# A change to a kernel

A Trainium2 kernel in Tile for eight cores. Each change is traced through the code before it is run; then its result is given, and at the end why.

## The inputs

From the reference program:

~~~python
kernel_name = 'mk_seq_preln_d1_jaxref_r4_1f2186'
~~~

The reference program's inputs, by name, type and shape, before any split over the cores:

~~~text
L0_attn_x: bfloat16 [1, 4096, 512]
L0_attn_A_log: bfloat16 [512, 16]
L0_attn_D: bfloat16 [512]
L0_attn_x_proj_w: bfloat16 [160, 512]
L0_attn_dt_proj_w: bfloat16 [512, 128]
L0_attn_dt_proj_b: bfloat16 [512]
L0_ffn_router_logits: bfloat16 [512, 8]
L0_ffn_gating_einsum: bfloat16 [8, 2, 512, 512]
L0_ffn_linear: bfloat16 [8, 512, 512]
L0_ffn_per_expert_scale: bfloat16 [8]
L0_ffn_router_scale: bfloat16 [512]
~~~

## The kernel

This version passes the check below. Lines that stand in the diff are not repeated here, as marked.

~~~python
import concourse.tile as tile
import concourse.bass as bass
from concourse import mybir
# ... lines 4 to 15 stand in the diff
        "L0_ffn_gating_einsum": (MESH, None, None, None),
    }
def kernel(tc, ins, outs):
    nc = tc.nc
# ... lines 20 to 300 stand in the diff
~~~

## The check

Each version is built for the chip and then run in the instruction-level simulator with its race detector on. The run must end, and the outputs must be finite and agree with the reference within bounds. A version can fail by a data race, a semaphore race, a deadlock, NaN or inf, wrong values, a read of memory that it has not written, or a refusal by the build. The simulator fills memory that was never written with NaN and refuses most reads of bytes that still belong to an earlier tile. Tile gives a tile its slot at its first write; tiles of one tag take their slots in the order in which the code first writes them, while other ready work may be reordered; a deadlock over slots is found when the kernel is built. The race detector takes semaphore waits and drains, with what follows from them, as order. Queue order serves between TensorE's matmuls and transposes, except in the row-tile case below; on another engine it does not order a compute instruction's write after an earlier compute instruction's read, whatever the distance. It also counts as data races, when nothing orders them, two engines on one PSUM bank and 32-partition quadrant, reads included; two matmuls from different row tiles of one tiling mode into one bank and quadrant; and two Pool instructions in which different Q7 cores both read or both write the same 16 partitions, the cores being counted from each operand's start partition. A wait on an engine's compute instruction covers its earlier compute instructions. Most reads of SBUF or PSUM bytes last written under another tensor's name are refused, padding included.

## Change 1, to the kernel above

~~~diff
--- before.py
+++ after.py
@@ -4,12 +4,15 @@
 from concourse.kernels.custom_comms.mesh import tile_mesh_allgather_device, tile_mesh_alltoall_device
 F32 = mybir.dt.float32
 BF = mybir.dt.bfloat16
-I32 = mybir.dt.int32
 OP = mybir.AluOpType
 AF = mybir.ActivationFunctionType
 AX = mybir.AxisListType
+ET = mybir.EngineType
 G = [list(range(8))]
 MESH = ("core_a", "core_b", "hbm")
+CH = [128, 128, 128, 128]
+NC = len(CH)
+BASE = [8 * sum(CH[:c]) for c in range(NC)]
 def input_shard_spec():
     return {
         "L0_attn_A_log": (MESH, None),
@@ -20,281 +23,443 @@
     x = ins["L0_attn_x"]
     out = outs[0]
     pid = nc.sync.partition_id()
-    with tc.sbuf_pool(name="w", bufs=1) as W, tc.sbuf_pool(name="per", bufs=1) as S:
-        pro_cm = tc.sbuf_pool(name="pro", bufs=1)
-        P = pro_cm.__enter__()
-        nhalf = S.tile([128, 1], F32, name="nhalf")
+    dld = [nc.dram_tensor(f"dld{c}", [64, 8, n], F32) for c, n in enumerate(CH)]
+    bcd = [nc.dram_tensor(f"bcd{c}", [32, 8, n], F32) for c, n in enumerate(CH)]
+    ogd = [nc.dram_tensor(f"ogd{c}", [n, 8, 512], BF) for c, n in enumerate(CH)]
+    with tc.sbuf_pool(name="w", bufs=1) as W, tc.sbuf_pool(name="sc", bufs=2) as A:
+        early_cm = tc.sbuf_pool(name="early", bufs=1)
+        E = early_cm.__enter__()
+        xb = W.tile([128, NC, 512], BF, name="xb")
+        wx = E.tile([128, 512], BF, name="wx")
+        wbc = E.tile([32, 512], BF, name="wbc")
+        wdt = E.tile([128, 4, 128], BF, name="wdt")
+        brow = W.tile([1, 8, 2, 64], BF, name="brow")
+        gl = E.tile([128, 8, 512], BF, name="gl")
+        dbc = W.tile([128, 512], BF, name="dbc")
+        alog = E.tile([8, 128], BF, name="alog")
+        rw = E.tile([128, 4, 8], BF, name="rw")
+        rs = E.tile([4, 128], BF, name="rs")
+        pes = W.tile([128, 8], BF, name="pes")
+        def ldx(c):
+            n = CH[c]
+            nc.sync.dma_start(out=xb[0:n, c, :], in_=x[0, bass.ds(pid * n + BASE[c], n), :])
+        nc.scalar.dma_start(out=wx[:], in_=ins["L0_attn_x_proj_w"][0:128, :])
+        nc.scalar.dma_start(out=wdt[:], in_=ins["L0_attn_dt_proj_w"].rearrange("(a p) r -> p a r", p=128))
+        ldx(0)
+        nc.sync.dma_start(out=wbc[:], in_=ins["L0_attn_x_proj_w"][128:160, :])
+        for k in range(2):
+            nc.sync.dma_start(out=brow[:, :, k, :], in_=ins["L0_attn_dt_proj_b"].rearrange("(o s d) -> o s d", o=1, s=8))
+        nc.sync.dma_start(out=gl[:], in_=ins["L0_ffn_gating_einsum"][0].rearrange("g (a p) f -> p (g a) f", p=128))
+        nc.sync.dma_start(out=alog[:], in_=ins["L0_attn_A_log"].rearrange("(j d) n -> j (d n)", j=8))
+        nc.sync.dma_start(out=dbc[:], in_=ins["L0_attn_D"][:].partition_broadcast(128))
+        for c in range(1, NC):
+            ldx(c)
+        nc.sync.dma_start(out=rw[:], in_=ins["L0_ffn_router_logits"].rearrange("(a p) e -> p a e", p=128))
+        nc.sync.dma_start(out=rs[:], in_=ins["L0_ffn_router_scale"].rearrange("(a p) -> a p", p=128))
+        nc.sync.dma_start(out=pes[:], in_=ins["L0_ffn_per_expert_scale"][:].partition_broadcast(128))
+        nhalf = W.tile([128, 1], F32, name="nhalf")
+        idb = W.tile([128, 128], BF, name="idb")
+        idf = W.tile([128, 128], F32, name="idf")
+        seld = W.tile([128, 8, 128], BF, name="seld")
+        idd = W.tile([128, 2, 128], BF, name="idd")
+        sel32 = W.tile([128, 4, 32], F32, name="sel32")
+        ones = W.tile([1, 128], BF, name="ones")
         nc.vector.memset(nhalf[:], -0.5)
-        def rsqrt(o, i, eps):
-            nc.vector.tensor_scalar(o, i, eps, None, OP.add)
-            nc.gpsimd.tensor_tensor(o, o, nhalf[:], OP.pow)
-        xb = P.tile([128, 4, 512], BF, name="xb")
-        for q in range(4):
-            nc.sync.dma_start(out=xb[:, q, :], in_=x[0, bass.ds(pid * 128 + q * 1024, 128), :])
-        wx = P.tile([128, 512], BF, name="wx")
-        wbc = P.tile([64, 512], BF, name="wbc")
-        wdt = P.tile([128, 4, 128], BF, name="wdt")
-        nc.scalar.dma_start(out=wx[:], in_=ins["L0_attn_x_proj_w"][0:128, :])
-        nc.scalar.dma_start(out=wbc[0:32, :], in_=ins["L0_attn_x_proj_w"][128:160, :])
-        nc.scalar.dma_start(out=wbc[32:64, :], in_=ins["L0_attn_x_proj_w"][128:160, :])
-        nc.scalar.dma_start(out=wdt[:], in_=ins["L0_attn_dt_proj_w"].rearrange("(a p) r -> p a r", p=128))
-        alog = P.tile([8, 128], BF, name="alog")
-        nc.scalar.dma_start(out=alog[:], in_=ins["L0_attn_A_log"].rearrange("(j d) n -> j (d n)", j=8))
-        bt = P.tile([8, 2, 64], BF, name="bt")
-        for k in range(2):
-            nc.scalar.dma_start(out=bt[:, k, :], in_=ins["L0_attn_dt_proj_b"].rearrange("(s d) -> s d", s=8))
-        gl = P.tile([128, 8, 512], BF, name="gl")
-        nc.sync.dma_start(out=gl[:], in_=ins["L0_ffn_gating_einsum"][0].rearrange("g (a p) f -> p (g a) f", p=128))
-        rw = P.tile([128, 4, 8], BF, name="rw")
-        nc.scalar.dma_start(out=rw[:], in_=ins["L0_ffn_router_logits"].rearrange("(a p) e -> p a e", p=128))
-        rs = P.tile([4, 128], BF, name="rs")
-        nc.scalar.dma_start(out=rs[:], in_=ins["L0_ffn_router_scale"].rearrange("(a p) -> a p", p=128))
-        dbc = P.tile([128, 512], BF, name="dbc")
-        nc.scalar.dma_start(out=dbc[:], in_=ins["L0_attn_D"][:].partition_broadcast(128))
-        pes = S.tile([128, 8], BF, name="pes")
-        nc.scalar.dma_start(out=pes[:], in_=ins["L0_ffn_per_expert_scale"][:].partition_broadcast(128))
-        lin = W.tile([128, 8, 4, 512], BF, name="lin")
-        for e in range(8):
-            nc.sync.dma_start(out=lin[:, e], in_=ins["L0_ffn_linear"][e].rearrange("(a p) f -> p a f", p=128))
-        idb = S.tile([128, 128], BF, name="idb")
-        idf = S.tile([128, 128], F32, name="idf")
-        seld = S.tile([128, 8, 128], BF, name="seld")
-        selb = S.tile([64, 2, 128], BF, name="selb")
-        idd = P.tile([128, 2, 128], BF, name="idd")
-        sel8 = S.tile([128, 8], F32, name="sel8")
-        if True:
-            C = P
-            it = C.tile([128, 128], F32, name="it")
-            t1 = C.tile([128, 1024], BF, name="t1")
-            kw = dict(allow_small_or_imprecise_dtypes=True)
-            nc.gpsimd.iota(it[:, 0:128], pattern=[[-1, 128]], base=0, channel_multiplier=1, **kw)
-            nc.vector.tensor_scalar(idf[:], it[:, 0:128], 0.0, None, OP.is_equal)
-            nc.vector.tensor_copy(idb[:], idf[:])
-            it2 = C.tile([128, 2, 2, 64], F32, name="it2")
-            nc.gpsimd.iota(it2[:], pattern=[[-64, 2], [0, 2], [-1, 64]], base=0, channel_multiplier=1, **kw)
-            nc.vector.tensor_scalar(idd[:], it2[:].rearrange("p a b c -> p a (b c)"), 0.0, None, OP.is_equal)
-            it3 = C.tile([128, 8, 8, 16], BF, name="it3")
+        nc.vector.memset(ones[:], 1.0)
+        kw = dict(allow_small_or_imprecise_dtypes=True)
+        it = E.tile([128, 128], F32, name="it")
+        nc.gpsimd.iota(it[:], pattern=[[-1, 128]], base=0, channel_multiplier=1, **kw)
+        nc.vector.tensor_scalar(idf[:], it[:], 0.0, None, OP.is_equal)
+        nc.vector.tensor_copy(idb[:], idf[:])
+        it2 = E.tile([128, 2, 2, 64], F32, name="it2")
+        nc.gpsimd.iota(it2[:], pattern=[[-64, 2], [0, 2], [-1, 64]], base=0, channel_multiplier=1, **kw)
+        nc.vector.tensor_scalar(idd[:], it2[:].rearrange("p a b c -> p a (b c)"), 0.0, None, OP.is_equal)
+        def consts():
+            t1 = E.tile([128, 1024], BF, name="t1")
+            it3 = E.tile([128, 8, 8, 16], BF, name="it3")
             nc.gpsimd.iota(it3[:], pattern=[[-8, 8], [-1, 8], [0, 16]], base=0, channel_multiplier=1, **kw)
             i3 = it3[:].rearrange("p a b c -> p (a b c)")
-            sd = seld[:].rearrange("p a b -> p (a b)")
             nc.vector.tensor_scalar(t1[:], i3, 0.0, None, OP.is_equal)
-            nc.vector.scalar_tensor_tensor(sd, i3, 64.0, t1[:], OP.is_equal, OP.add)
-            it4 = C.tile([64, 2, 8, 16], F32, name="it4")
-            nc.gpsimd.iota(it4[:], pattern=[[-16, 2], [0, 8], [-1, 16]], base=0, channel_multiplier=1, **kw)
-            i4 = it4[:].rearrange("p a b c -> p (a b c)")
-            nc.vector.tensor_scalar(t1[0:64, 0:256], i4, 0.0, None, OP.is_equal)
-            nc.vector.scalar_tensor_tensor(selb[:].rearrange("p a b -> p (a b)"), i4, 32.0, t1[0:64, 0:256], OP.is_equal, OP.add)
-            it5 = C.tile([128, 8], F32, name="it5")
-            nc.gpsimd.iota(it5[:], pattern=[[-16, 8]], base=0, channel_multiplier=1, **kw)
-            nc.vector.tensor_scalar(t1[:, 0:8], it5[:], 0.0, None, OP.is_ge)
-            nc.vector.scalar_tensor_tensor(sel8[:], it5[:], 15.0, t1[:, 0:8], OP.is_le, OP.mult)
-        wxT = P.tile([128, 4, 128], BF, name="wxT")
-        wbcT = P.tile([128, 4, 64], BF, name="wbcT")
-        wdtT = P.tile([128, 8, 2, 64], BF, name="wdtT")
-        asc = S.tile([128, 8], F32, name="asc")
-        bias = P.tile([128, 8], F32, name="bias")
-        rwf = S.tile([128, 4, 8], F32, name="rwf")
+            nc.vector.scalar_tensor_tensor(seld[:].rearrange("p a b -> p (a b)"), i3, 64.0, t1[:], OP.is_equal, OP.add)
+            it5 = E.tile([128, 4, 32], F32, name="it5")
+            t2 = E.tile([128, 128], F32, name="t2")
+            nc.gpsimd.iota(it5[:], pattern=[[128, 4], [-16, 32]], base=0, channel_multiplier=1, **kw)
+            i5 = it5[:].rearrange("p a b -> p (a b)")
+            nc.vector.tensor_scalar(t2[:], i5, 0.0, None, OP.is_ge)
+            nc.vector.scalar_tensor_tensor(sel32[:].rearrange("p a b -> p (a b)"), i5, 15.0, t2[:], OP.is_le, OP.mult)
+        wxT = W.tile([128, 4, 128], BF, name="wxT")
+        wbcT = W.tile([128, 4, 32], BF, name="wbcT")
+        wdtT = W.tile([128, 8, 2, 64], BF, name="wdtT")
+        asc = W.tile([128, 8], F32, name="asc")
+        rwf = W.tile([128, 4, 8], F32, name="rwf")
         wg = W.tile([128, 8, 4, 1024], BF, name="wg")
-        xd = S.tile([128, 4, 512], F32, name="xd")
-        recd = S.tile([128, 8, 512], BF, name="recd")
-        recu = S.tile([128, 8, 512], BF, name="recu")
-        recb = S.tile([64, 8, 512], BF, name="recb")
-        with tc.psum_pool(name="pps", bufs=1) as PP:
-            uh = P.tile([128, 4, 512], BF, name="uh")
-            ul = P.tile([128, 4, 512], BF, name="ul")
-            for q in range(4):
-                st = P.tile([128, 6], F32, name="st", bufs=4)
-                mv = P.tile([128, 2], F32, name="mv", bufs=4)
-                rstd = P.tile([128, 1], F32, name="rstd", bufs=4)
-                nc.vector.bn_stats(st[:], xb[:, q, :])
-                nc.vector.bn_aggr(mv[:], st[:])
-                rsqrt(rstd[:], mv[:, 1:2], 1e-5)
-                u = P.tile([128, 512], F32, name="u", bufs=2)
-                nc.vector.tensor_scalar(u[:], xb[:, q, :], mv[:, 0:1], rstd[:], OP.subtract, OP.mult)
-                nc.scalar.copy(uh[:, q, :], u[:])
-                nc.vector.tensor_sub(ul[:, q, :], u[:], uh[:, q, :])
-                nc.gpsimd.tensor_mul(xd[:, q, :], u[:], dbc[:])
-                nc.gpsimd.tensor_add(xd[:, q, :], xd[:, q, :], xb[:, q, :])
-            tp = PP.tile([128, 4, 128], BF, name="tp", bufs=2)
-            for a in range(4):
-                nc.tensor.transpose(tp[:, a, :], wx[:, a * 128:(a + 1) * 128], idb[:])
-            nc.scalar.copy(wxT[:], tp[:])
-            tp = PP.tile([128, 4, 128], BF, name="tp", bufs=2)
-            for a in range(4):
-                nc.tensor.transpose(tp[:, a, 0:64], wbc[:, a * 128:(a + 1) * 128], idb[0:64, 0:64])
-            nc.scalar.copy(wbcT[:], tp[:, :, 0:64])
-            tp = PP.tile([128, 4, 128], BF, name="tp", bufs=2)
-            for a in range(4):
-                nc.tensor.transpose(tp[:, a, :], wdt[:, a, :], idb[:])
-            for k in range(2):
-                nc.scalar.copy(wdtT[:, :, k, :], tp[:].rearrange("p a (s d) -> p (a s) d", s=2))
-            sm = PP.tile([128, 128], BF, name="sm")
-            nc.tensor.transpose(sm[:, 0:8], alog[:], idb[0:8, 0:8])
-            nc.tensor.transpose(sm[:, 16:24], bt[:].rearrange("p a b -> p (a b)"), idb[0:8, 0:8])
-            nc.tensor.transpose(sm[:, 32:36], rs[:], idb[0:4, 0:4])
-            nc.scalar.activation(asc[:], sm[:, 0:8], AF.Exp)
-            nc.vector.tensor_scalar(asc[:], asc[:], -1.0, None, OP.mult)
-            nc.vector.tensor_copy(bias[:], sm[:, 16:24])
-            rsT = P.tile([128, 4], F32, name="rsT")
-            nc.vector.tensor_scalar(rsT[:], sm[:, 32:36], float(512.0 ** -0.5), None, OP.mult)
-            for a in range(4):
-                nc.vector.tensor_scalar(rwf[:, a, :], rw[:, a, :], rsT[:, a:a + 1], None, OP.mult)
-            uT = P.tile([128, 4, 2, 512], BF, name="uT")
-            for a in range(4):
-                tpu = PP.tile([128, 2, 512], BF, name="tpu", bufs=2)
+        hlast = W.tile([128, 8], F32, name="hlast")
+        with tc.psum_pool(name="qps", bufs=1) as Q:
+            def bank(tag, shape, dt=F32):
+                return Q.tile(shape, dt, name=tag, bufs=2)
+            xds, recus, BCs = {}, {}, {}
+            def prologue(c):
+                n = CH[c]
+                st = A.tile([128, 6], F32, name="st")
+                mv = A.tile([128, 2], F32, name="mv")
+                rstd = A.tile([128, 1], F32, name="rstd")
+                xc = xb[0:n, c, :]
+                nc.vector.bn_stats(st[0:n], xc)
+                nc.vector.bn_aggr(mv[0:n], st[0:n])
+                nc.vector.tensor_scalar(rstd[0:n], mv[0:n, 1:2], 1e-5, None, OP.add)
+                nc.gpsimd.tensor_tensor(rstd[0:n], rstd[0:n], nhalf[0:n], OP.pow)
+                yield
+                u = A.tile([128, 512], F32, name="u", bufs=1)
+                uh = A.tile([128, 512], BF, name="uh", bufs=1)
+                ul = A.tile([128, 512], BF, name="ul", bufs=1)
+                nc.vector.tensor_scalar(u[0:n], xc, mv[0:n, 0:1], rstd[0:n], OP.subtract, OP.mult)
+                nc.scalar.copy(uh[0:n], u[0:n])
+                nc.vector.tensor_sub(ul[0:n], u[0:n], uh[0:n])
+                yield
+                uT = A.tile([128, 4, 2, n], BF, name="uT", bufs=1)
                 for k, src in enumerate((uh, ul)):
-                    for q in range(4):
-                        nc.tensor.transpose(tpu[:, k, q * 128:(q + 1) * 128], src[:, q, a * 128:(a + 1) * 128], idb[:])
-                nc.vector.tensor_copy(uT[:, a], tpu[:])
-            ps_r = PP.tile([128, 512], F32, name="psa", bufs=2)
-            ps_b = PP.tile([128, 512], F32, name="psa", bufs=2)
-            for a in range(4):
+                    tp = bank("gp", [128, 4, n], BF)
+                    for a in range(4):
+                        nc.tensor.transpose(tp[:, a, :], src[0:n, a * 128:(a + 1) * 128], idb[0:n, 0:n])
+                    if k:
+                        nc.vector.tensor_copy(uT[:, :, k, :], tp[:])
+                    else:
+                        nc.scalar.copy(uT[:, :, k, :], tp[:])
+                yield
+                ps_r = bank("up", [128, n])
+                ps_b = bank("up", [32, n])
+                for dst, w in ((ps_r, wxT), (ps_b, wbcT)):
+                    for k in range(2):
+                        for a in range(4):
+                            nc.tensor.matmul(dst[:], w[:, a, :], uT[:, a, k, :], start=(a + k == 0), stop=(a + k == 4))
+                drh = A.tile([128, n], BF, name="drh", bufs=1)
+                drl = A.tile([128, n], BF, name="drl", bufs=1)
+                nc.scalar.copy(drh[:], ps_r[:])
+                nc.vector.tensor_sub(drl[:], ps_r[:], drh[:])
+                paybc = A.tile([32, n], F32, name="paybc", bufs=1)
+                nc.scalar.copy(paybc[:], ps_b[:])
+                yield
+                sp = A.tile([128, 8, n], F32, name="sp", bufs=1)
+                payu = A.tile([128, 8, n], BF, name="payu", bufs=1)
+                for hf in range(2):
+                    ps = bank("gp", [128, 4, n])
+                    for i in range(4):
+                        s = 4 * hf + i
+                        nc.tensor.matmul(ps[:, i, :], brow[:, s].rearrange("p a b -> p (a b)"), ones[:, 0:n], start=True, stop=False)
+                        lw = wdtT[:, s].rearrange("p a b -> p (a b)")
+                        nc.tensor.matmul(ps[:, i, :], lw, drh[:], start=False, stop=False)
+                        nc.tensor.matmul(ps[:, i, :], lw, drl[:], start=False, stop=True)
+                    nc.scalar.activation(sp[:, 4 * hf:4 * hf + 4, :], ps[:], AF.Softplus)
+                for hf in range(2):
+                    pu = bank("up", [128, 4, n])
+                    for i in range(4):
+                        s = 4 * hf + i
+                        for k in range(2):
+                            nc.tensor.matmul(pu[:, i, :], idd[:, s % 2, :], uT[:, s // 2, k, :], start=(k == 0), stop=(k == 1))
+                    sl = slice(4 * hf, 4 * hf + 4)
+                    nc.vector.tensor_mul(payu[0:64, sl, :], sp[0:64, sl, :], pu[0:64])
+                    nc.vector.tensor_mul(sp[64:128, sl, :], sp[64:128, sl, :], pu[64:128])
+                tile_mesh_alltoall_device(tc, dld[c][:], sp[0:64], replica_groups=G)
+                yield
+                nc.scalar.copy(payu[64:128], sp[64:128])
+                nc.vector.tensor_sub(payu[64:128], sp[64:128], payu[64:128])
+                recu = A.tile([128, 8, n], BF, name="recu")
+                tile_mesh_allgather_device(tc, bcd[c][:], paybc[:], "R p f -> S p R f", replica_groups=G)
+                tile_mesh_alltoall_device(tc, recu[:], payu[:], replica_groups=G)
+                recus[c] = recu
+                yield
+                xd = A.tile([128, 512], F32, name="xd")
+                nc.gpsimd.tensor_mul(xd[0:n], u[0:n], dbc[0:n])
+                nc.gpsimd.tensor_add(xd[0:n], xd[0:n], xc)
+                xds[c] = xd
+                yield
+            def ldbc(c):
+                T = 8 * CH[c]
+                r = []
                 for k in range(2):
-                    nc.tensor.matmul(ps_r[:], wxT[:, a, :], uT[:, a, k, :], start=(a + k == 0), stop=(a + k == 4))
-            for a in range(4):
+                    t = A.tile([128, T], F32, name="Bq" if k == 0 else "Cq")
+                    nc.sync.dma_start(out=t[:], in_=bcd[c][16 * k:16 * k + 16].rearrange("p r t -> p (r t)").unsqueeze(0).broadcast_to([8, 16, T]))
+                    r.append(t)
+                BCs[c] = r
+            def wprep():
+                tp = bank("gp", [128, 4, 128], BF)
+                for a in range(4):
+                    nc.tensor.transpose(tp[:, a, :], wx[:, a * 128:(a + 1) * 128], idb[:])
+                nc.scalar.copy(wxT[:], tp[:])
+                tp = bank("gp", [128, 4, 128], BF)
+                for a in range(4):
+                    nc.tensor.transpose(tp[:, a, :], wdt[:, a, :], idb[:])
                 for k in range(2):
-                    nc.tensor.matmul(ps_b[0:64, :], wbcT[:, a, :], uT[:, a, k, :], start=(a + k == 0), stop=(a + k == 4))
-            drh = P.tile([128, 512], BF, name="drh")
-            drl = P.tile([128, 512], BF, name="drl")
-            nc.scalar.copy(drh[:], ps_r[:])
-            nc.vector.tensor_sub(drl[:], ps_r[:], drh[:])
-            paybc = P.tile([64, 512], BF, name="paybc")
-            nc.scalar.copy(paybc[:], ps_b[0:64, :])
-            nc.vector.tensor_sub(paybc[32:64, :], ps_b[32:64, :], paybc[32:64, :])
-            payd = P.tile([128, 8, 512], BF, name="payd", tag="pay", bufs=2)
-            payu = P.tile([128, 8, 512], BF, name="payu", tag="pay", bufs=2)
-            for s in range(8):
-                delta = P.tile([128, 512], F32, name="delta", bufs=2)
-                duf = P.tile([128, 512], F32, name="duf", bufs=2)
-                ps = PP.tile([128, 512], F32, name="psa", bufs=2)
-                lw = wdtT[:, s].rearrange("p a b -> p (a b)")
-                nc.tensor.matmul(ps[:], lw, drh[:], start=True, stop=False)
-                nc.tensor.matmul(ps[:], lw, drl[:], start=False, stop=True)
-                nc.scalar.activation(delta[:], ps[:], AF.Softplus, bias=bias[:, s:s + 1])
-                nc.scalar.copy(payd[:, s, :], delta[:])
-                nc.gpsimd.tensor_sub(payd[64:128, s, :], delta[64:128, :], payd[64:128, s, :])
-                pu = PP.tile([128, 512], F32, name="pu", bufs=1)
-                for k in range(2):
-                    nc.tensor.matmul(pu[:], idd[:, s % 2, :], uT[:, s // 2, k, :], start=(k == 0), stop=(k == 1))
-                nc.vector.tensor_mul(duf[:], delta[:], pu[:])
-                nc.vector.tensor_copy(payu[:, s, :], duf[:])
-                nc.vector.tensor_sub(payu[64:128, s, :], duf[64:128, :], payu[64:128, s, :])
-            tile_mesh_alltoall_device(tc, recd[:], payd[:], replica_groups=G)
-            tile_mesh_alltoall_device(tc, recu[:], payu[:], replica_groups=G)
-            tile_mesh_allgather_device(tc, recb[:], paybc[:], "R p f -> S p R f", replica_groups=G)
-            wgT = P.tile([128, 4, 1024], BF, name="wgT", tag="pay", bufs=2)
-            for a in range(4):
-                tpu = PP.tile([128, 2, 512], BF, name="tpu", bufs=2)
+                    nc.vector.tensor_copy(wdtT[:, :, k, :], tp[:].rearrange("p a (s d) -> p (a s) d", s=2))
+                tp = bank("up", [128, 4, 32], BF)
+                for a in range(4):
+                    nc.tensor.transpose(tp[:, a, :], wbc[:, a * 128:(a + 1) * 128], idb[0:32, 0:32])
+                nc.scalar.copy(wbcT[:], tp[:])
+            def wprep2():
+                sm = bank("up", [128, 64], BF)
+                nc.tensor.transpose(sm[:, 0:8], alog[:], idb[0:8, 0:8])
+                nc.tensor.transpose(sm[:, 32:36], rs[:], idb[0:4, 0:4])
+                nc.scalar.activation(asc[:], sm[:, 0:8], AF.Exp)
+                nc.vector.tensor_scalar(asc[:], asc[:], -1.0, None, OP.mult)
+                rsT = E.tile([128, 4], F32, name="rsT")
+                nc.vector.tensor_scalar(rsT[:], sm[:, 32:36], float(512.0 ** -0.5), None, OP.mult)
+                for a in range(4):
+                    nc.vector.tensor_scalar(rwf[:, a, :], rw[:, a, :], rsT[:, a:a + 1], None, OP.mult)
+            wgT = E.tile([128, 4, 1024], BF, name="wgT")
+            def wgate(a):
+                tpu = Q.tile([128, 2, 512], BF, name="du")
                 for m in range(8):
                     nc.tensor.transpose(tpu[:, m // 4, (m % 4) * 128:(m % 4 + 1) * 128], gl[:, m, a * 128:(a + 1) * 128], idb[:])
                 nc.vector.tensor_copy(wgT[:, a, :], tpu[:].rearrange("p a b -> p (a b)"))
-            tile_mesh_allgather_device(tc, wg[:].rearrange("p r a h -> p r (a h)"), wgT[:].rearrange("p a h -> p (a h)"),
-                                       "R p f -> S p R f", replica_groups=G)
-        pro_cm.__exit__(None, None, None)
-        with tc.sbuf_pool(name="sc", bufs=2) as A, tc.psum_pool(name="qps", bufs=1) as Q:
-            hlast = S.tile([128, 8], F32, name="hlast")
-            yrs = {}
-            def scan(q):
-                Bq = A.tile([128, 1024], F32, name="Bq", bufs=1)
-                Cq = A.tile([128, 1024], F32, name="Cq", bufs=1)
-                for k, dst in enumerate((Bq, Cq)):
-                    for g in range(2):
-                        ps = Q.tile([128, 512], F32, name="dl", bufs=2)
-                        nc.tensor.matmul(ps[:], selb[:, k, :], recb[:, 4 * g:4 * g + 4, q * 128:(q + 1) * 128], start=True, stop=True)
-                        nc.scalar.copy(dst[:, g * 512:(g + 1) * 512], ps[:])
-                yps = Q.tile([128, 8, 64], F32, name="yps", bufs=1)
-                for j in range(8):
-                    dA = A.tile([128, 1024], F32, name="dA")
-                    du = Q.tile([128, 1024], F32, name="du", bufs=1)
-                    for g in range(2):
-                        ps = Q.tile([128, 512], F32, name="dl", bufs=2)
-                        nc.tensor.matmul(ps[:], seld[:, j, :], recd[:, 4 * g:4 * g + 4, q * 128:(q + 1) * 128], start=True, stop=True)
-                        nc.scalar.activation(dA[:, g * 512:(g + 1) * 512], ps[:], AF.Exp, scale=asc[:, j:j + 1])
-                        nc.tensor.matmul(du[:, g * 512:(g + 1) * 512], seld[:, j, :], recu[:, 4 * g:4 * g + 4, q * 128:(q + 1) * 128], start=True, stop=True)
-                    dbu = A.tile([128, 1024], F32, name="dbu")
-                    nc.vector.tensor_mul(dbu[:], du[:], Bq[:])
-                    h = A.tile([128, 1024], F32, name="h")
-                    nc.vector.tensor_tensor_scan(h[:], dA[:], dbu[:], 0.0 if q == 0 else hlast[:, j:j + 1], OP.mult, OP.add)
-                    nc.gpsimd.tensor_copy(hlast[:, j:j + 1], h[:, 1023:1024])
-                    nc.gpsimd.tensor_mul(h[:], h[:], Cq[:])
-                    for b in range(8):
-                        nc.tensor.matmul(yps[:, b, j * 8:(j + 1) * 8], h[:, b * 128:(b + 1) * 128], sel8[:], start=True, stop=True, skip_group_check=True)
-                ysb = A.tile([128, 8, 64], F32, name="ysb", bufs=1)
-                nc.scalar.copy(ysb[:], yps[:])
-                yr = A.tile([128, 8, 64], F32, name="yr")
-                tile_mesh_alltoall_device(tc, yr[:], ysb[:], replica_groups=G)
-                yrs[q] = yr
-            def moe(q):
-                yr = yrs[q]
+                tile_mesh_allgather_device(tc, wg[:, :, a, :], wgT[:, a, :], "R p f -> S p R f", replica_groups=G, stream="w")
+            steps = [(c, j) for c in range(NC) for j in range(8)]
+            X, Y, DU, yps, yrs = {}, {}, {}, {}, {}
+            def ld(s):
+                if s >= len(steps):
+                    return
+                c, j = steps[s]
+                T = 8 * CH[c]
+                if j == 0:
+                    ldbc(c)
+                X[s] = A.tile([128, T], F32, name="X", bufs=5)
+                nc.sync.dma_start(out=X[s][:], in_=dld[c][8 * j:8 * j + 8].rearrange("p r t -> p (r t)").unsqueeze(1).broadcast_to([8, 16, T]))
+            def duB(s):
+                if s >= len(steps):
+                    return
+                c, j = steps[s]
+                n = CH[c]
+                DU[s] = Q.tile([128, 8 * n], F32, name="du")
+                for g in range(2):
+                    nc.tensor.matmul(DU[s][:, g * 4 * n:(g + 1) * 4 * n], seld[:, j, :], recus[c][:, 4 * g:4 * g + 4, :], start=True, stop=True)
+            def ex(s):
+                if s >= len(steps):
+                    return
+                c, j = steps[s]
+                nc.scalar.activation(X[s][:], X[s][:], AF.Exp, scale=asc[:, j:j + 1])
+            def db(s):
+                if s >= len(steps):
+                    return
+                c, j = steps[s]
+                Y[s] = A.tile([128, 8 * CH[c]], F32, name="Y", bufs=3)
+                nc.vector.tensor_mul(Y[s][:], DU[s][:], BCs[c][0][:])
+            def sc(s):
+                c, j = steps[s]
+                T = 8 * CH[c]
+                nc.vector.tensor_tensor_scan(Y[s][:], X[s][:], Y[s][:], 0.0 if c == 0 else hlast[:, j:j + 1], OP.mult, OP.add)
+                if c < NC - 1:
+                    nc.scalar.copy(hlast[:, j:j + 1], Y[s][:, T - 1:T])
+            def pm(s):
+                c, j = steps[s]
+                nc.gpsimd.tensor_mul(X[s][:], Y[s][:], BCs[c][1][:])
+            def ns(s):
+                if s < 0:
+                    return
+                c, j = steps[s]
+                n = CH[c]
+                if j == 0:
+                    yps[c] = Q.tile([128, 2, 2 * n], F32, name="y")
+                for g in range(4):
+                    nc.tensor.matmul(yps[c][32 * g:32 * g + 32, j // 4, :], sel32[:, j % 4, :], X[s][:, g * 2 * n:(g + 1) * 2 * n],
+                                     start=(j % 4 == 0), stop=(j % 4 == 3), tile_position=(0, 32 * g), skip_group_check=True)
+            M = {}
+            def post(c):
+                n = CH[c]
+                ysb = A.tile([128, 2, 2 * n], F32, name="u2T", bufs=1)
+                nc.scalar.copy(ysb[:], yps[c][:])
+                yT = bank("gp", [128, 2, 2, 128])
+                for jh in range(2):
+                    for tb in range(2):
+                        nc.tensor.transpose(yT[0:n, jh, tb, :], ysb[:, jh, tb * n:(tb + 1) * n], idf[:])
+                yt = A.tile([128, 8, 64], F32, name="yt", bufs=1)
+                for jh in range(2):
+                    nc.scalar.copy(yt[0:n, :, jh * 32:(jh + 1) * 32].rearrange("p (g t) c -> p t g c", t=2),
+                                   yT[0:n, jh].rearrange("p t (g c) -> p t g c", g=4))
+                yr = A.tile([128, 8, 64], F32, name="yr", bufs=1)
+                tile_mesh_alltoall_device(tc, yr[0:n], yt[0:n], replica_groups=G)
+                yield
+                yield
                 x1 = A.tile([128, 512], F32, name="x1")
-                nc.vector.tensor_add(x1[:], yr[:].rearrange("p a b -> p (a b)"), xd[:, q, :])
                 st = A.tile([128, 6], F32, name="st")
                 mv = A.tile([128, 2], F32, name="mv")
                 rstd = A.tile([128, 1], F32, name="rstd")
                 r2 = A.tile([128, 1], F32, name="r2")
-                nc.vector.bn_stats(st[:], x1[:])
-                nc.vector.bn_aggr(mv[:], st[:])
-                rsqrt(rstd[:], mv[:, 1:2], 1e-5)
-                nc.vector.tensor_mul(r2[:], mv[:, 1:2], rstd[:])
-                nc.vector.tensor_mul(r2[:], r2[:], rstd[:])
-                rsqrt(r2[:], r2[:], 1e-6)
-                u2 = A.tile([128, 512], F32, name="u2", bufs=1)
-                nc.vector.tensor_scalar(u2[:], x1[:], mv[:, 0:1], rstd[:], OP.subtract, OP.mult)
-                tps = Q.tile([128, 4, 128], F32, name="mp", bufs=3)
-                for a in range(4):
-                    nc.tensor.transpose(tps[:, a, :], u2[:, a * 128:(a + 1) * 128], idf[:])
-                u2T = A.tile([128, 4, 128], F32, name="u2T", bufs=1)
-                u2b = A.tile([128, 4, 128], BF, name="u2b")
+                nc.vector.tensor_add(x1[0:n], yr[0:n].rearrange("p a b -> p (a b)"), xds[c][0:n])
+                nc.vector.bn_stats(st[0:n], x1[0:n])
+                nc.vector.bn_aggr(mv[0:n], st[0:n])
+                nc.vector.tensor_scalar(rstd[0:n], mv[0:n, 1:2], 1e-5, None, OP.add)
+                nc.gpsimd.tensor_tensor(rstd[0:n], rstd[0:n], nhalf[0:n], OP.pow)
+                yield
+                u2 = A.tile([128, 512], F32, name="u", bufs=1)
+                nc.vector.tensor_scalar(u2[0:n], x1[0:n], mv[0:n, 0:1], rstd[0:n], OP.subtract, OP.mult)
+                nc.vector.tensor_mul(r2[0:n], mv[0:n, 1:2], rstd[0:n])
+                nc.vector.tensor_mul(r2[0:n], r2[0:n], rstd[0:n])
+                nc.vector.tensor_scalar(r2[0:n], r2[0:n], 1e-6, None, OP.add)
+                nc.gpsimd.tensor_tensor(r2[0:n], r2[0:n], nhalf[0:n], OP.pow)
+                tps = bank("gp", [128, 4, n])
+                for a in range(4):
+                    nc.tensor.transpose(tps[:, a, :], u2[0:n, a * 128:(a + 1) * 128], idf[0:n, 0:n])
+                u2T = A.tile([128, 4, n], F32, name="u2T", bufs=1)
+                u2b = A.tile([128, 4, n], BF, name="u2b")
                 nc.scalar.copy(u2T[:], tps[:])
-                nc.vector.tensor_copy(u2b[:], u2T[:])
-                lps = Q.tile([128, 8], F32, name="mp", bufs=3)
-                for a in range(4):
-                    nc.tensor.matmul(lps[:], u2T[:, a, :], rwf[:, a, :], start=(a == 0), stop=(a == 3))
+                nc.scalar.copy(u2b[:], tps[:])
+                yield
+                lps = bank("up", [128, 8])
+                for a in range(4):
+                    nc.tensor.matmul(lps[0:n], u2T[:, a, :], rwf[:, a, :], start=(a == 0), stop=(a == 3))
                 lg = A.tile([128, 16], F32, name="lg")
                 mx = A.tile([128, 8], F32, name="mx")
                 nm = A.tile([128, 1], F32, name="nm")
                 rep = A.tile([128, 16], F32, name="rep")
-                ex = A.tile([128, 8], F32, name="ex")
+                exx = A.tile([128, 8], F32, name="exx")
                 wt = A.tile([128, 8], F32, name="wt")
                 sm = A.tile([128, 1], F32, name="sm")
-                nc.vector.memset(lg[:, 8:16], -3e38)
-                nc.vector.tensor_scalar(lg[:, 0:8], lps[:], r2[:], None, OP.mult)
-                nc.vector.max(mx[:], lg[:, 0:8])
-                nc.vector.tensor_scalar(nm[:], mx[:, 0:1], -1.0, None, OP.mult)
-                nc.vector.memset(mx[:, 2:8], -3e38)
-                nc.vector.match_replace(rep[:], mx[:], lg[:], 3e38)
-                nc.scalar.activation(ex[:], lg[:, 0:8], AF.Exp, bias=nm[:])
-                nc.vector.tensor_tensor(wt[:], rep[:, 0:8], lg[:, 0:8], OP.not_equal)
-                nc.vector.tensor_mul(wt[:], wt[:], ex[:])
-                nc.vector.reduce_sum(sm[:], wt[:], axis=AX.X)
-                nc.vector.reciprocal(sm[:], sm[:])
-                nc.vector.scalar_tensor_tensor(wt[:], wt[:], sm[:], pes[:], OP.mult, OP.mult)
-                for e in range(8):
-                    gp = Q.tile([128, 4, 128], F32, name="mp", bufs=3)
-                    up = Q.tile([128, 4, 128], F32, name="mp", bufs=3)
-                    for k, dst in enumerate((gp, up)):
-                        for m in range(4):
-                            for a in range(4):
-                                c = k * 512 + m * 128
-                                nc.tensor.matmul(dst[:, m, :], wg[:, e, a, c:c + 128], u2b[:, a, :], start=(a == 0), stop=(a == 3))
-                    ge = A.tile([128, 512], BF, name="ge")
-                    ac = A.tile([128, 4, 128], BF, name="ac")
-                    nc.scalar.activation(ge[:], gp[:].rearrange("p a b -> p (a b)"), AF.Gelu_apprx_tanh)
-                    nc.vector.tensor_mul(ac[:].rearrange("p a b -> p (a b)"), up[:].rearrange("p a b -> p (a b)"), ge[:])
-                    op = Q.tile([128, 512], F32, name="mp", bufs=3)
-                    for m in range(4):
-                        nc.tensor.matmul(op[:], ac[:, m, :], lin[:, e, m, :], start=(m == 0), stop=(m == 3))
-                    nc.vector.scalar_tensor_tensor(x1[:], op[:], wt[:, e:e + 1], x1[:], OP.mult, OP.add)
-                ob = A.tile([128, 512], BF, name="ob")
-                nc.vector.tensor_copy(ob[:], x1[:])
-                og = A.tile([128, 8, 512], BF, name="og", bufs=1)
-                tile_mesh_allgather_device(tc, og[:], ob[:], "R p f -> S p R f", replica_groups=G)
-                nc.sync.dma_start(out=out[0, q * 1024:(q + 1) * 1024, :].rearrange("(r p) f -> p r f", p=128), in_=og[:])
-            scan(0)
-            scan(1)
-            moe(0)
-            scan(2)
-            moe(1)
-            scan(3)
-            moe(2)
-            moe(3)
+                nc.vector.memset(lg[0:n, 8:16], -3e38)
+                nc.vector.tensor_scalar(lg[0:n, 0:8], lps[0:n], r2[0:n], None, OP.mult)
+                nc.vector.max(mx[0:n], lg[0:n, 0:8])
+                nc.vector.tensor_scalar(nm[0:n], mx[0:n, 0:1], -1.0, None, OP.mult)
+                nc.vector.memset(mx[0:n, 2:8], -3e38)
+                nc.vector.match_replace(rep[0:n], mx[0:n], lg[0:n], 3e38)
+                nc.scalar.activation(exx[0:n], lg[0:n, 0:8], AF.Exp, bias=nm[0:n])
+                nc.vector.tensor_tensor(wt[0:n], rep[0:n, 0:8], lg[0:n, 0:8], OP.not_equal)
+                nc.vector.tensor_mul(wt[0:n], wt[0:n], exx[0:n])
+                nc.vector.reduce_sum(sm[0:n], wt[0:n], axis=AX.X)
+                nc.vector.reciprocal(sm[0:n], sm[0:n])
+                nc.vector.scalar_tensor_tensor(wt[0:n], wt[0:n], sm[0:n], pes[0:n], OP.mult, OP.mult)
+                wtp = bank("up", [8, n])
+                nc.tensor.transpose(wtp[:], wt[0:n], idf[0:n, 0:n])
+                wT = A.tile([8, n], BF, name="wT", bufs=1)
+                nc.vector.tensor_copy(wT[:], wtp[:])
+                wb = A.tile([128, 8, n], BF, name="wb")
+                for hf in range(2):
+                    wbp = bank("up", [128, 4, n])
+                    for i in range(4):
+                        e = 4 * hf + i
+                        nc.tensor.matmul(wbp[:, i, :], idb[0:8, e:e + 1].broadcast_to([8, 128]), wT[:], start=True, stop=True)
+                    nc.scalar.copy(wb[:, 4 * hf:4 * hf + 4, :], wbp[:])
+                M[c] = dict(x1=x1, u2b=u2b, wb=wb)
+                experts.extend((c, e) for e in range(8))
+                yield
+            experts, GU, ACT_ = [], {}, {}
+            def uw(k):
+                c, e = k
+                m = M[c]
+                n = CH[c]
+                t = A.tile([128, 4, n], BF, name="u2w", bufs=3)
+                nc.gpsimd.tensor_mul(t[:], m["u2b"][:], m["wb"][:, e:e + 1, :].broadcast_to([128, 4, n]))
+                m[e] = t
+            def gu(k):
+                c, e = k
+                m = M[c]
+                n = CH[c]
+                gp = bank("gp", [128, 4, n])
+                up = bank("up", [128, 4, n])
+                for kk, (dst, src) in enumerate(((gp, m["u2b"]), (up, m[e]))):
+                    for h in range(4):
+                        for a in range(4):
+                            o = kk * 512 + h * 128
+                            nc.tensor.matmul(dst[:, h, :], wg[:, e, a, o:o + 128], src[:, a, :], start=(a == 0), stop=(a == 3))
+                GU[k] = (gp, up)
+            def act(k):
+                c, e = k
+                n = CH[c]
+                gp, up = GU.pop(k)
+                ge = A.tile([128, 4, n], BF, name="ge")
+                ub = A.tile([128, 4, n], BF, name="ub")
+                nc.scalar.activation(ge[:], gp[:], AF.Gelu_apprx_tanh)
+                nc.scalar.copy(ub[:], up[:])
+                ACT_[k] = (ge, ub)
+            def mul(k):
+                c, e = k
+                n = CH[c]
+                ge, ub = ACT_.pop(k)
+                ac = A.tile([128, 4, n], BF, name="ac")
+                nc.vector.tensor_mul(ac[:], ub[:], ge[:])
+                ACT_[k] = ac
+            def dn(k):
+                c, e = k
+                n = CH[c]
+                ac = ACT_.pop(k)
+                if e == 0:
+                    M[c]["acc"] = Q.tile([128, 512], F32, name="acc")
+                acc = M[c]["acc"]
+                for h in range(4):
+                    nc.tensor.matmul(acc[0:n], ac[:, h, :], lin[:, e, h, :], start=(e == 0 and h == 0), stop=(e == 7 and h == 3), skip_group_check=True)
+                if e == 7:
+                    ob = A.tile([128, 512], BF, name="ob", bufs=1)
+                    nc.vector.tensor_add(ob[0:n], acc[0:n], M[c]["x1"][0:n])
+                    tile_mesh_allgather_device(tc, ogd[c][:], ob[0:n], "R p f -> S p R f", replica_groups=G)
+                    nc.sync.dma_start(out=out[0, BASE[c]:BASE[c] + 8 * n, :].rearrange("(r p) f -> p r f", p=n), in_=ogd[c][:])
+            p0 = prologue(0)
+            next(p0)
+            next(p0)
+            wprep()
+            for _ in p0:
+                pass
+            consts()
+            wprep2()
+            for a in range(4):
+                wgate(a)
+            early_cm.__exit__(None, None, None)
+            lin_cm = tc.sbuf_pool(name="lin", bufs=1, reuse_waits="tile")
+            L = lin_cm.__enter__()
+            lin = L.tile([128, 8, 4, 512], BF, name="lin")
+            for s in range(3):
+                ld(s)
+            for e in range(8):
+                nc.scalar.dma_start(out=lin[:, e], in_=ins["L0_ffn_linear"][e].rearrange("(a p) f -> p a f", p=128))
+            man = tc.manual_schedule(engines={ET.PE, ET.Activation, ET.DVE, ET.Pool, ET.SP})
+            man.__enter__()
+            tasks = []
+            def run_tasks():
+                for t in list(tasks):
+                    if next(t, "end") == "end":
+                        tasks.remove(t)
+            ex(0)
+            duB(0)
+            db(0)
+            NS = len(steps)
+            pend, cur, s = [], [], 0
+            while True:
+                scanning = s < NS
+                if not scanning and not (tasks or experts or cur or pend):
+                    break
+                even = s % 2 == 0
+                if scanning:
+                    ld(s + 3)
+                if even:
+                    pend, cur = cur, experts[:2]
+                    del experts[:2]
+                    if scanning:
+                        ex(s + 1)
+                        ex(s + 2)
+                    for k in pend:
+                        mul(k)
+                    if pend:
+                        dn(pend[0])
+                    for k in cur:
+                        uw(k)
+                if not even and len(cur) > 1:
+                    gu(cur[1])
+                if not even and len(pend) > 1:
+                    dn(pend[1])
+                if scanning:
+                    duB(s + 1)
+                    ns(s - 1)
+                    sc(s)
+                    pm(s)
+                    db(s + 1)
+                elif s == NS:
+                    ns(s - 1)
+                if even and cur:
+                    gu(cur[0])
+                if not even:
+                    for k in cur:
+                        act(k)
+                if s % 8 == 0 and 8 <= s <= NS:
+                    tasks.append(post(s // 8 - 1))
+                if s % 8 == 0 and s // 8 + 1 < NC and scanning:
+                    tasks.append(prologue(s // 8 + 1))
+                run_tasks()
+                s += 1
+            man.__exit__(None, None, None)
+            lin_cm.__exit__(None, None, None)
~~~

### Trace

1. The diff in order.
 - Header: `I32` goes. `ET`, `CH = [128]*4`, `NC`, and `BASE` = 0, 1024, 2048, 3072 arrive.
 - DRAM: `dld`, `bcd`, `ogd` are added, one of each per chunk.
 - Pools: W, A (`sc`, bufs=2), E (`early`), then L in E's place; one PSUM pool Q with tags gp, up, du, y, acc.
 - Loads and constants: weights into E or W; `sel32` replaces `sel8`; `selb` goes.
 - `prologue(c)`: a generator; exchanges go to `dld`, `bcd`, `recu`.
 - `ldbc`, `ld`, `duB`, `ex`, `db`, `sc`, `pm`, `ns`: the scan, cut into steps (c, j), 32 in all.
 - `post`, `uw`, `gu`, `act`, `mul`, `dn`: the expert part, also in steps.
 - Main loop under `tc.manual_schedule` on five engines.

2. Does PSUM fit? gp has 2 slots of 4×128×4 = 2048 bytes, 2 banks; up also 2. `du` is 1024×4 = 4096 bytes, 2 banks. y is 2×256×4 = 2048, one bank, and acc is 512×4 = 2048, one bank. The total is 8, and the Trainium skill's PSUM page gives 8 banks per partition. It closes exactly.

3. Does SBUF fit once `lin` stands?
 - W: xb 4096, brow 2048, dbc 1024, pes and nhalf 64, idb 256, idf 512, seld 2048, idd 512, sel32 512, ones 256, wxT 1024, wbcT 256, wdtT 2048, asc 32, rwf 128, wg 65536, hlast 32: 80384.
 - A, first part: st, mv, rstd, r2 256; u 2048; uh and ul 2048; uT 2048; drh, drl, paybc 1024; sp 4096; payu 2048; recu 4096; xd 4096: 21760.
 - A, second part: Bq and Cq 16384, X 20480, Y 12288, u2T, yt, yr 6144, x1 4096, u2b 2048, lg to sm 576, wT 256, wb 4096, u2w 3072, ge, ub, ac 6144, ob 1024: 76608.
 - A is 98368; W plus A is 178752. With lin's 32768 the sum is 211520, against about 208 KiB. It fits by about 1,300 bytes. E holds about 26720 and is smaller than lin.

4. Do the col-tiled matmuls in `ns` clear each other's sums? Groups g = 0..3 write partitions 32g to 32g+31 of bank y, so each has its own quadrant. The half j//4 = 1 starts at j = 4, after j = 3 stopped half 0; clearing bits leaves that data. No later matmul adds to half 0. That closes.

5. Does X, with 5 slots, block? At step s, `ld(s + 3)` reuses the slot of X[s-2]. The last reader is `ns(s-2)`, written in iteration s-1. The releasing matmul comes earlier in the code, so the wait can be met. For s = 2, X[5] reuses X[0], last read by `ns(0)` in iteration 1. It closes.

6. Can gp and up cross-wait? At s = 18, `gu(cur[0])` holds one slot of each until `act` at s = 19, while `prologue(3)` then makes its two `tp` tiles one after another. The copy out of the first comes before the second's first write, so one free slot suffices. `gu(cur[1])` at s = 19 takes the second slot before `act`. This closes under free-pool slot allocation.

7. Who writes `dld[c]` and `bcd[c]` before `ld` reads them? For c = 0, `for _ in p0` runs the whole prologue before `ld(0)`, and both are written first. That chunk closes.

8. For c = 1 the loop is counted by hand. The pieces of `prologue`, split at each `yield`, are: 1 statistics; 2 u, uh, ul; 3 uT; 4 drh, drl, paybc; 5 sp and `tile_mesh_alltoall_device(tc, dld[c][:], ...)`; 6 payu and `tile_mesh_allgather_device(tc, bcd[c][:], paybc[:], ...)`, then recu; 7 xd. `tasks.append(prologue(s // 8 + 1))` occurs at s = 0, and `run_tasks()` in the same iteration runs piece 1. So piece 2 is at s = 1, piece 3 at 2, piece 4 at 3, piece 5 at 4, piece 6 at 5.

9. When does the read come? `ld(s + 3)` stands at the top of the iteration. steps[8] is (1, 0), reached at s = 5. There `if j == 0: ldbc(c)` issues the DMA from `bcd[1][0:16]` and `bcd[1][16:32]` into Bq and Cq. `run_tasks()`, holding piece 6, stands at the bottom of the same iteration. `dld[1]` was written at s = 4, so the X load is sound, but both `bcd[1]` loads precede the only write of `bcd[1]`.

10. Can another line close this? `bcd` has a separate tensor per chunk, so chunk 0's gather does not fill `bcd[1]`. SP is among the manually scheduled engines. Tile tracks dependencies in the order in which the code makes accesses, so it sees a read followed by a write: at best the gather waits for the load. No earlier write of `bcd[1]` exists to make the load wait. Every core runs this same order, so a peer's gather into this core also comes after its own early load.

11. What follows? Bq and Cq of chunk 1 take bytes never written, which the simulator fills with NaN. `db(8)` at s = 7 multiplies `BCs[1][0]` with `DU[8]`, and the scan carries the result onward. The same lead recurs for chunk 2: `prologue(2)` starts at s = 8, its piece 6 is at s = 13, and `ld(16)` is at s = 13. Chunk 3 repeats it at s = 21.

12. Are the other exchange users sound? `recus[1]` is set at s = 5 and read by `duB(8)` at s = 7. `xds[1]` is made at s = 6, long before post(1). `ogd[c]` is gathered immediately before its store. These close.

13. Weighing: space and banks fit. The read of `bcd[1]` ahead of its first write is fixed by program order on every schedule. It should be met as a read of unwritten memory, with NaN in the data as its other face; a race report on those DRAM bytes is less likely.

Verdict before the run: it reads memory that it has not written, or goes out of bounds (chance of passing: 6 in 100).

### Result

The version deadlocked.

~~~text
concourse.bass_interp.DeadlockException: Deadlock detected!
Tile u_782 (needed by I-783, InstTensorScalarPtr from kernel.py::293) is waiting for a slot of tag 'u' (without tag= or offset=, a tile's tag is its name) of pool 'sc' (bufs=1); all of that tag's slots are held by u_723.
If the tiles on a line above must be live at the same time, raise bufs= for their tag or give some of them another tag.
Core 0, ins I-784, InstTensorTensor from kernel.py::294 deadlocked waiting for instruction I-783, InstTensorScalarPtr from kernel.py::293 to start in instruction I-784
Core 0, ins I-785, InstTensorTensor from kernel.py::295 deadlocked waiting for instruction I-784, InstTensorTensor from kernel.py::294 to complete in instruction I-785
Core 0, ins I-786, InstTensorScalarPtr from kernel.py::296 deadlocked waiting for instruction I-785, InstTensorTensor from kernel.py::295 to complete in instruction I-786
Core 0, ins I-787, InstTensorTensor from kernel.py::297 deadlocked waiting for instruction I-786, InstTensorScalarPtr from kernel.py::296 to complete in instruction I-787
Core 0, ins I-789, InstMatmult from kernel.py::300 deadlocked waiting for instruction I-783, InstTensorScalarPtr from kernel.py::293 to complete in instruction I-789
Core 0, ins I-790, InstMatmult from kernel.py::300 deadlocked waiting for instruction I-783, InstTensorScalarPtr from kernel.py::293 to complete in instruction I-790
Core 0, ins I-790, InstMatmult from kernel.py::300 deadlocked waiting for instruction I-789, InstMatmult from kernel.py::300 to start in instruction I-790
Core 0, ins I-791, InstMatmult from kernel.py::300 deadlocked waiting for instruction I-790, InstMatmult from kernel.py::300 to start in instruction I-791
Core 0, ins I-791, InstMatmult from kernel.py::300 deadlocked wa
~~~

## Trying a fix

Tile u_782, needed by I-783 (line 293), is refused the one slot of tag 'u', held by u_723. The following lines 294 to 300 match `post`, whose `u2` takes `name="u", bufs=1`. The holder is likely `prologue(2)`'s `u`. That generator starts at s = 8, writes `u` at s = 9 and reads it last for `xd` at s = 14; `post(0)` writes `u2` at s = 11. In manual order that wait cannot end. The shared tag in `u2` set it off. `prologue(3)` and `post(1)` repeat it at 17, 19, 22. A second slot costs 2048 bytes against about 1,300 left, and an early `xd` blocks on `xds[0]`; `yt`'s slot is idle by then. Steps 8 to 11 hold too: the `bcd` gather must precede `ldbc`. The printed message is cut.

~~~diff
--- before.py
+++ after.py
@@ -161,9 +161,9 @@
                     nc.vector.tensor_mul(sp[64:128, sl, :], sp[64:128, sl, :], pu[64:128])
                 tile_mesh_alltoall_device(tc, dld[c][:], sp[0:64], replica_groups=G)
+                tile_mesh_allgather_device(tc, bcd[c][:], paybc[:], "R p f -> S p R f", replica_groups=G)
                 yield
                 nc.scalar.copy(payu[64:128], sp[64:128])
                 nc.vector.tensor_sub(payu[64:128], sp[64:128], payu[64:128])
                 recu = A.tile([128, 8, n], BF, name="recu")
-                tile_mesh_allgather_device(tc, bcd[c][:], paybc[:], "R p f -> S p R f", replica_groups=G)
                 tile_mesh_alltoall_device(tc, recu[:], payu[:], replica_groups=G)
                 recus[c] = recu
@@ -290,5 +290,5 @@
                 nc.gpsimd.tensor_tensor(rstd[0:n], rstd[0:n], nhalf[0:n], OP.pow)
                 yield
-                u2 = A.tile([128, 512], F32, name="u", bufs=1)
+                u2 = A.tile([128, 512], F32, name="yt", bufs=1)
                 nc.vector.tensor_scalar(u2[0:n], x1[0:n], mv[0:n, 0:1], rstd[0:n], OP.subtract, OP.mult)
                 nc.vector.tensor_mul(r2[0:n], mv[0:n, 1:2], rstd[0:n])
~~~

Tag `yt` has 2048 bytes, so space is unchanged. `u2` at s = 11 waits only for the sends of `yt` from s = 8, and the next `yt` at s = 16 only for finished transposes. The gathers into `bcd` now stand at s = 4, 12 and 20, one iteration before their loads. Other tags, recounted per iteration, close. The risk lies in the cut message, the exchange library under manual scheduling, and races or bounds not yet reached. Chance of passing: 66 in 100.

The patched version passed the check.

The run confirms that `u2` in `yt`'s slot ends the cycle; the patched version was not run on a chip. It cures the fault for the check. Each chunk's next `yt` now also waits for `u2`'s transposes. Moving the `bcd` gather fits the counted order, but no run tested it alone. "an early `xd` blocks on `xds[0]`" is true only of a wait and is false as a reason against that fix: with `xd` in piece 2, Pool's wait at s = 9 ends with DVE's add at s = 10, which by code order does not need Pool's blocked work.

## Why change 1 failed

A held slot passes on only when its holder's last access, here a read, has run. A reader later in the code is harmless on an engine free to reach it; under `tc.manual_schedule` this one stands on Pool behind the `OP.pow` on `r2`, which needs `u2`'s write first. That follows from code order. Before the change, `u` and `u2` had separate tags in separate pools, and `pro_cm` closed before `moe` ran.

On a chip. The build stops while the instructions are being ordered, so no program exists and nothing reaches a chip.

The trace in hindsight. Step 3 counted `u 2048` once, which is the right size, but never asked whose lifetimes share that slot. Step 5 tested slot lifetimes for X and step 6 for gp and up; no step did so for `u`. Step 12 asked only whether `xds[1]` was made before its use; its answer is true, but it left out how long piece 7 keeps `u` in its slot.

Steps 8 to 11 found a different thing, and their order is as counted. Its result was not run, since the build stopped first; in the patched version the gather stands in piece 5, ahead of the load. Step 13's expectation that the version would fail at this read is false, and so is the verdict, because a slot cycle is found while the kernel is built.

To carry over. When generators are interleaved under a manual schedule, list every tag that two of them use, and compare the tiles alive at once with its `bufs`. Where a tile must take a slot that is still held, check that the holder's last access comes before the new tile's first write in the code, or stands on another engine that can reach it without needing anything ordered after that write. A size total does not show this.
